# A change to a kernel

A Trainium2 kernel in raw Bass. Each change is traced through the code before it is run; then its result is given, and at the end why.

## The inputs

The reference program's inputs, by name, type and shape:

~~~text
x: float32 [4, 512, 512]
fside_BxS2xS2_0: float32 [4, 512, 512]
ctx_1024: float32 [4, 512, 256]
L0_attn_q_weight: float32 [512, 512]
L0_attn_k_weight: float32 [512, 512]
L0_attn_v_weight: float32 [512, 512]
L0_attn_o_weight: float32 [512, 512]
L0_attn_q_bias: float32 [512]
L0_attn_k_bias: float32 [512]
L0_attn_v_bias: float32 [512]
L0_attn_o_bias: float32 [512]
L0_ffn_router_w: float32 [8, 512]
L0_ffn_w1: float32 [2048, 512]
L0_ffn_b1: float32 [2048]
L0_ffn_w2: float32 [512, 2048]
L0_ffn_b2: float32 [512]
~~~

## The kernel

This version passes the check below. Parts that the changes do not touch are left out, as marked.

~~~python
from contextlib import ExitStack
import concourse.bass as bass
from concourse import mybir
F32, BF16, F16, U32 = mybir.dt.float32, mybir.dt.bfloat16, mybir.dt.float16, mybir.dt.uint32
ALU, ACT, AX = mybir.AluOpType, mybir.ActivationFunctionType, mybir.AxisListType
RMAX = bass.bass_isa.ReduceOp.max
P = 128
B, S, D = 4, 512, 512
T = B * S
NT = T // P
CT = D // P
HEADS, DH = 32, 16
CHUNK = 64
NC = T // CHUNK
# ... lines 15 to 42 left out
class Own:
    def __init__(self, eng, sem):
        self.eng, self.sem, self.n = eng, sem, 0
    def __call__(self, ins):
        self.n += 1
        ins.then_inc(self.sem, 1)
        self.eng.wait_ge(self.sem, self.n)
def decoder_kernel(nc, x, fside, ctxw, wq, wk, wv, wo, wt, brows, router, w1, b1, w2, b2, out):
    ctx = ExitStack()
    with ctx:
        def sb(name, shape, dt=F32):
            return ctx.enter_context(nc.sbuf_tensor(name, shape, dt))
        def sem(name):
            return ctx.enter_context(nc.semaphore(name))
# ... lines 57 to 138 left out
        SWV, SWO = sb("SWV", [P, D]), sb("SWO", [P, D])
        identf, ones = sb("identf", [P, P]), sb("ones", [P, P])
# ... lines 141 to 147 left out
        sw, swi, wamax = sb("sw", [P, 4, CT]), sb("swi", [P, 4, CT]), sb("wamax", [P, CT])
        brow = sb("brow", [4, D])
        hot = sb("hot", [P, S], BF16)
        PARTS = 3 * NC // B
        COMB, GROUP = HB[0:8, 0, 0:64].bitcast(BF16), HB[0:4, 0, 128:256]
        small = {n: sb(n, [P, CT * NC]) for n in ("mx", "mn", "cbias", "cmax", "ind", "pw", "inv", "pws", "sc")}
        tm, tmaxb, s0, s0i = sb("tm", [P, NC]), sb("tmaxb", [P, NC]), sb("s0", [P, NC]), sb("s0i", [P, NC])
        s0col = sb("s0col", [P, NT])
        top_bits = sb("top_bits", [P, NC], U32)
        AQ = sb("AQ", [P, 2, CT, NC])
        CBY = HB[:, 0:3]
        NM = SWV[:, 144:144 + 16 * RING].rearrange("p (r n) -> p r n", r=RING)
        identh = SWV[:, 208:272].bitcast(F16)
# ... lines 161 to 165 left out
        bound, bounds, qk_scale = sb("bound", [P, 4]), sb("bounds", [P, 4]), sb("qk_scale", [P, 4])
        lr, ls, lsi = sb("lr", [P, CT]), sb("ls", [P, CT]), sb("lsi", [P, CT])
        roots = small["mx"][:, 2 * CT:4 * CT].rearrange("p (a i) -> p a i", a=2)
        lmax = small["mx"][:, 0:2 * CT].rearrange("p (a i) -> p a i", a=2)
        lsc = [small["sc"][:, 2 * CT * c:2 * CT * (c + 1)].rearrange("p (a i) -> p a i", a=2) for c in range(2)]
        lin = [small["inv"][:, 2 * CT * c:2 * CT * (c + 1)].rearrange("p (a i) -> p a i", a=2) for c in range(2)]
        at = [0]
# ... lines 173 to 195 left out
        same = route(E)
# ... lines 197 to 211 left out
        fsum = small["cmax"][:, 0:3]
        fsumb = small["cmax"][:, 15:16]
        spare = small["cmax"][:, 16:17]
        ftop = small["cmax"][:, 3:6]
        froot = small["cmax"][:, 6:8]
        fbound = small["cmax"][:, 8:10]
        fw = small["cmax"][:, 10:12]
        fback1, fhid, fback2 = (small["cmax"][:, n:n + 1] for n in (12, 13, 14))
# ... lines 220 to 223 left out
        QKS = [dram(f"{n}_split", [3, NI, 2 * DH, 2, S], F16) for n in "qk"]
        PICKS = [[slab[4][0:4, lo + P * n:lo + P * n + P] for n in range(3)] for lo in (6144, 5888)]
        CBX = [t.rearrange("p (c r) -> p c r", c=CT) for t in (slab[3][:, 7680:8192], slab[4][:, 5376:5888])]
        CBT = small["mn"][:, :].rearrange("p (c n) -> p c n", c=CT)
        RDEN = dram("reciprocals", [NI * GH, S])
        BCN = B * CT * (S // CHUNK)
        def bc(ap):
            return ap.unsqueeze(2).broadcast_to([P, ap.shape[1], CHUNK])
# ... lines 232 to 235 left out
        def over_channels(ap):
            return ap[:, :].rearrange("p (b c n) -> p c b n", b=B, c=CT)
        Q_HALF, Q_DVE, Q_ACT = 64, 92, 36
        PASSES = ("bias", "round", "back")
        def quantised(lo, hi):
            a = slab[1][:, CHUNK * lo:CHUNK * hi]
            return a, by_chunk(a)
        x_in = [sem(f"x_in{b}") for b in range(B)]
        w_in = [sem(f"w_in{m}") for m in range(4)]
        b_in, wt_in, dgi_ready, hot_ready, swi_ready, swi_out = (
            sem(n) for n in ("b_in", "wt_in", "dgi_ready", "hot_ready", "swi_ready", "swi_out"))
        hot_mm, dgo_ready = sem("hot_mm"), sem("dgo_ready")
        dve_own, pool_own = sem("dve_own"), sem("pool_own")
        consts = sem("consts")
        sw_ready, w_scaled, wi_ready, wb_tr, wb_out = (
            sem(n) for n in ("sw_ready", "w_scaled", "wi_ready", "wb_tr", "wb_out"))
        ve_ready, rstd_ready, rows_ready, rows_tr, rows_out = (
            sem(n) for n in ("ve_ready", "rstd_ready", "rows_ready", "rows_tr", "rows_out"))
        tm_ready, tmax_ready, qs_ready, q_dve, q_act, q_step = (
            sem(n) for n in ("tm_ready", "tmax_ready", "qs_ready", "q_dve", "q_act", "q_step"))
        qb_ready = sem("qb_ready")
# ... lines 257 to 264 stand in the diff
        s_ready, s_free, ms_ready, mt_ready, mt_copied = (
            sem(n) for n in ("s_ready", "s_free", "ms_ready", "mt_ready", "mt_copied"))
        mrow_in = [sem("mrow_in0"), sem("mrow_in1")]
        st_ready, probs, vst_ready, pv_done, cx_copied = (
            sem(n) for n in ("st_ready", "probs", "vst_ready", "pv_done", "cx_copied"))
        cx_out = [sem("cx_out0"), sem("cx_out1")]
        den_in, rden_out = sem("den_in"), sem("rden_out")
        rb_in = [sem("rb_in0"), sem("rb_in1")]
        rd_ready, rb_mm = sem("rd_ready"), sem("rb_mm")
        norm_done = sem("norm_done")
        o_mm, o_scaled, x1_done, x1_pool = (sem(n) for n in ("o_mm", "o_scaled", "x1_done", "x1_pool"))
        lw_in = [sem(f"lw_in{n}") for n in range(4)]
        l_xabs, l_wabs, l_h2, l_max, l_maxt, l_ratio, l_root, l_roots, l_row, l_xs, l_scale, l_xq, l_wq, l_qt, l_rowt, l_out = (
            sem("l_" + n) for n in ("xabs", "wabs", "h2", "max", "maxt", "ratio", "root", "roots", "row", "xs", "scale", "xq", "wq", "qt",
                                    "rowt", "out"))
        l_wmax, l_mm, l_h, l_silu = sem("l_wmax"), sem("l_mm"), sem("l_h"), sem("l_silu")
        x2_done, x2_out, w1_in, w2_in, b12_in, rw_in = (
            sem(n) for n in ("x2_done", "x2_out", "w1_in", "w2_in", "b12_in", "rw_in"))
        lgt_ready, logit_tr, wt_out, rwt_ready, logit_mm, lg_ready, lg_exp = (
            sem(n) for n in ("lgt_ready", "logit_tr", "wt_out", "rwt_ready", "logit_mm", "lg_ready", "lg_exp"))
        oh_ready, cum_ready, any_ready, rank_ready, place_ready, slot_mm, same_ready, tot_mm, tot_ready = (
            sem(n) for n in ("oh_ready", "cum_ready", "any_ready", "rank_ready", "place_ready", "slot_mm", "same_ready",
                             "tot_mm", "tot_ready"))
        sid_ready = sem("sid_ready")
        xg_in = [sem(f"xg_in{t}") for t in range(ST)]
        sq_ready, b1_ready, f_mm, f_sum, f_top, f_scales, wt_lo, x_lo, gelu_done, hid_lo = (
            sem(n) for n in ("sq_ready", "b1_ready", "f_mm", "f_sum", "f_top", "f_scales", "wt_lo", "x_lo", "gelu_done", "hid_lo"))
        f1_mm, gelu_out, f2_mm, y_ready, y_out = (sem(n) for n in ("f1_mm", "gelu_out", "f2_mm", "y_ready", "y_out"))
# ... lines 293 to 323 left out
        def early_pairs(u):
            first = sum(PAIRS_AT[:u])
            return list(enumerate(EARLY_PAIRS))[first:first + PAIRS_AT[u]]
# ... lines 327 to 338 left out
        def _(sp):
# ... lines 340 to 356 left out
            def load_qk(i, r):
                for a in range(2):
                    for m, dst in enumerate((QP, KP)):
                        src = QKS[m][:, bass.ds(i, 1), DH * a:DH * a + DH].rearrange("s i j h q -> j (s i) (h q)")
                        sp.dma_start(dst[LOW * a:LOW * a + MROW, r].rearrange("p h q -> p (h q)"),
                                     src).then_inc(qk_in[r], 16)
            def store_split(u):
                sp.wait_ge(qk_l, u + 1)
                half, m, o = u // 8, u % 2, u % 8 // 2
                for slot, part in enumerate((Q_PARTS, K_PARTS)[m]):
# ... lines 367 to 373 left out
            for u in range(NT):
# ... lines 375 to 377 left out
                if u == 2:
                    sp.wait_ge(kp_ready, 2)
# ... lines 380 to 383 left out
                if u == 7:
                    sp.wait_ge(kp_ready, RING)
# ... lines 386 to 390 left out
            def send_context(i, r):
# ... lines 392 to 394 left out
                den = CXS[DH:P:32, r % 2]
                if last:
                    sp.dma_start(DENS_F[16 * (r % 2):16 * (r % 2) + 16], den).then_inc(den_in, 16)
                for h in range(GH):
                    p0 = 64 * (r % 2) + DH * h
                    dst = CTX[p0:p0 + DH, g] if isinstance(i, int) else slab[1][p0:p0 + DH, bass.ds((i - r % 2) * (S // 2), S)]
                    sp.dma_start(dst, CXS[32 * h:32 * h + DH, r % 2]).then_inc(cx_out[r % 2], 16)
# ... lines 402 to 408 left out
            def load_reciprocals(i, slot):
# ... lines 410 to 412 left out
                sp.dma_start(RB[:, slot], rows.unsqueeze(1).broadcast_to([ROWS_F, DH, S])).then_inc(rb_in[slot], 16)
# ... lines 414 to 440 left out
            sp.dma_start(b2row, b2.unsqueeze(0).broadcast_to([P, D])).then_inc(b12_in, 16)
            sp.wait_ge(x2_done, 3)
            sp.dma_start(WRAW1, w1.rearrange("(c p) f -> p c f", p=P)).then_inc(w1_in, 16)
            for k, b in enumerate((0, 2, 1, 3)):
# ... lines 445 to 450 left out
        def _(pool):
            own = Own(pool, pool_own)
            own(nc.gpsimd.memset(identf[:, :], 0.0))
            nc.gpsimd.affine_select(out=identf[:, :], in_=identf[:, :], compare_op=ALU.not_equal, fill=1.0, base=0,
# ... lines 455 to 460 left out
            nc.gpsimd.memset(rnd[:, 1:2], -ROUND).then_inc(consts, 1)
            def diagonal(dst, scale, signal):
                nc.gpsimd.tensor_tensor(dst.rearrange("p (o q) -> p o q", q=P),
                                        identf[:, :].unsqueeze(1).broadcast_to([P, CT, P]),
                                        scale.unsqueeze(2).broadcast_to([P, CT, P]), ALU.mult).then_inc(signal, 1)
            def weight_diagonals(m):
                pool.wait_ge(sw_ready, m + 1)
                diagonal(DGI[:, m], swi[:, m], dgi_ready)
                if m == 3:
                    diagonal(DGS[:, 0], sw[:, m], dg_ready)
            own(nc.gpsimd.memset(below[:, :], -1.0))
            nc.gpsimd.affine_select(out=below[:, :], in_=below[:, :], compare_op=ALU.is_ge, fill=0.0, base=-1,
                                    pattern=[[-1, 2]], channel_multiplier=1).then_inc(consts, 1)
            def inv_std(lo, hi, k):
                pool.wait_ge(ve_ready, k)
                r, v, h = (by_chain(a[:, :])[:, :, lo:hi] for a in (rstd, ve, half))
                nc.gpsimd.tensor_tensor(r, v, h, ALU.pow).then_inc(rstd_ready, 1)
# ... lines 478 to 483 stand in the diff
            inv_std(0, 2, 1)
            pool.wait_ge(bound_ready, 1)
            nc.gpsimd.partition_all_reduce(bounds[:, :], bound[:, :], P, RMAX).then_inc(bounds_ready, 1)
            weight_diagonals(2)
            weight_diagonals(3)
            quantise(1)
            for u in range(NT):
                pool.wait_ge(qk_h, u + 1)
                nc.gpsimd.tensor_tensor(SPLIT[:, u % 3, 1], XF[u % 3], SPLIT[:, u % 3, 0], ALU.subtract).then_inc(qk_l, 1)
            pool.wait_ge(v_scaled, NT)
            own(nc.gpsimd.memset(VST[:, :, :, :, DH:32], 1.0))
            nc.gpsimd.tensor_copy(SWX.rearrange("p (b c k) -> p b c k", b=B, k=2),
                                  sw[:, 2].unsqueeze(1).unsqueeze(3).broadcast_to([P, B, CT, 2])).then_inc(norm_done, NORM_FREE)
            pool.wait_ge(norm_done, NORM_FREE)
            def normalise(i, slot):
                pool.wait_ge(rb_in[slot], (i - 1 - 2 * slot) * 4)
                for c in cx_out:
                    pool.wait_ge(c, (i - 3) * 40)
                spread, part = RB[:, slot], slab[1][:, bass.ds((i - 5) * (S // 2), S)]
                nc.gpsimd.tensor_tensor(spread, spread, SWX[:, bass.ds(i - 5, 1)].broadcast_to([P, S]), ALU.mult).then_inc(norm_done, 1)
                pool.wait_ge(norm_done, i)
                nc.gpsimd.tensor_tensor(part, part, spread, ALU.mult).then_inc(norm_done, 1)
            def body(i, r):
                wait(pool, pv_done, KB * (i - 1))
                src = slab[4][:, bass.ds(i * (KB * 64), KB * 64)].rearrange("p (k h j) -> p k h j", k=KB, h=GH)
                for k in range(KB):
                    ins = nc.gpsimd.tensor_copy(VST[:, r % 2, k, :, 0:DH], src[:, k])
# ... lines 511 to 513 left out
                if isinstance(i, int) and i == EARLY:
                    for q in range(4):
                        ins = nc.gpsimd.tensor_copy(SPREAD_F[:, q].rearrange("p (r j) -> p r j", j=DH),
                                                    identf[0:32, q:32:4].unsqueeze(2).broadcast_to([32, ROWS_F, DH]))
# ... lines 518 to 523 left out
            for n, t in enumerate(POOL_TILES):
# ... lines 525 to 561 left out
            for h in range(2):
                own(nc.gpsimd.tensor_copy(later[:, h].rearrange("p (t e) -> p t e", e=E),
                                          same.unsqueeze(1).broadcast_to([P, 2 * NT, E])))
# ... lines 565 to 570 left out
            def root_of_norm(k):
                pool.wait_ge(f_sum, k + 1)
                nc.gpsimd.tensor_tensor(froot[:, k:k + 1], froot[:, k:k + 1], half[:, 0:1], ALU.pow).then_inc(f_top, 1)
            root_of_norm(0)
            pool.wait_ge(sid_ready, 2)
            pool.wait_ge(x2_out, 16 * B)
            rows = out.rearrange("b s d -> (b s) d")
            for t in range(ST):
                nc.gpsimd.indirect_dma_start(XG[:, t], None, rows, bass.IndirectOffsetOnAxis(src[:, t:t + 1], 0),
                                             bounds_check=T - 1, oob_is_err=False).then_inc(xg_in[t], 16)
            root_of_norm(1)
            pool.wait_ge(sid_ready, 3)
            for t in range(ST):
                pool.wait_ge(y_ready, t + 1)
                nc.gpsimd.indirect_dma_start(rows, bass.IndirectOffsetOnAxis(sid[:, t:t + 1], 0), XG[:, t], None,
                                             bounds_check=T - 1, oob_is_err=False).then_inc(y_out, 16)
        @block.vector
        def _(dve):
# ... lines 589 to 594 stand in the diff
                own(nc.vector.tensor_scalar(sw[:, m], wamax[:, :], 1.0 / QMAX, 1e-9, ALU.mult, ALU.max))
                nc.vector.reciprocal(swi[:, m], sw[:, m]).then_inc(sw_ready, 1)
            def other_half_done(count):
                dve.wait_ge(x1_pool, count)
            def statistics(lo, hi):
                for t in range(lo, hi):
                    ins = nc.vector.bn_stats(stats[:, t], X[:, t])
                own(ins)
            def moments(lo, hi):
                for t in range(NT):
                    if lo <= t // KB % 2 < hi:
                        ins = nc.vector.bn_aggr(mv[:, t], stats[:, t])
                own(ins)
                nc.vector.tensor_scalar(by_chain(ve[:, :])[:, :, lo:hi], by_chain(mv[:, :, 1])[:, :, lo:hi], LN_EPS, None,
                                        ALU.add).then_inc(ve_ready, 1)
            def moments_of(b):
                for t in range(KB * b, KB * b + KB):
                    ins = nc.vector.bn_aggr(mv[:, t], stats[:, t])
# ... lines 613 to 615 left out
            def normal_rows(k, tiles, first=0):
                for n, t in enumerate(tiles, first):
# ... lines 618 to 621 left out
            def chunk_biases(lo, hi):
                mx, mn, sc, cbias = (small[n][:, lo:hi] for n in ("mx", "mn", "sc", "cbias"))
                own(nc.vector.tensor_tensor(sc, mx, mn, ALU.add))
                own(nc.vector.tensor_scalar(cbias, sc, 0.5, None, ALU.mult))
            def differences(lo, hi):
                _, v = quantised(lo, hi)
                own(nc.vector.tensor_tensor(v, v, bc(small["cbias"][:, lo:hi]), ALU.subtract))
            def extremes(b, first=0, count=CT):
# ... lines 630 to 632 left out
                nc.vector.tensor_reduce(small["mx"][:, lo:hi], v, AX.X, ALU.max)
                own(nc.vector.tensor_reduce(small["mn"][:, lo:hi], v, AX.X, ALU.min))
            def bound_of_scores():
                dve.wait_ge(b_in, 16)
                own(nc.vector.memset(bound[:, :], 0.0))
                own(nc.vector.tensor_reduce(bound[:, 0:2], sw[:, 0:2], AX.X, ALU.max))
                own(nc.vector.tensor_reduce(qk_scale[0:4, 0:1], brow[:, :], AX.X, ALU.max, apply_absolute_value=True))
                nc.vector.tensor_scalar(bound[0:4, 2:4], identf[0:4, 0:2], qk_scale[0:4, 0:1], None,
                                        ALU.mult).then_inc(bound_ready, 1)
            def scales_of_scores():
                dve.wait_ge(bounds_ready, 1)
                own(nc.vector.scalar_tensor_tensor(bounds[:, 0:2], bounds[:, 0:2], QK_BOUND, bounds[:, 2:4], ALU.mult, ALU.add))
                nc.vector.scalar_tensor_tensor(qk_scale[:, 2:3], bounds[:, 0:1], QK_TOP ** -2.0, bounds[:, 1:2], ALU.mult,
                                               ALU.mult).then_inc(scale_ready, 1)
                own(nc.vector.reciprocal(bounds[:, 2:4], bounds[:, 0:2]))
                own(nc.vector.tensor_scalar(qk_scale[:, 0:2], bounds[:, 2:4], QK_TOP, None, ALU.mult))
            def chunk_bias_parts(k, ps, scale, part, first=0):
                y = CBY[:, first:first + part.shape[1]]
                dve.wait_ge(cb_ready, k)
                own(nc.vector.tensor_tensor(y, ps, scale, ALU.mult))
                for g in range(2):
                    own(nc.vector.tensor_copy(part, y))
                    ins = nc.vector.scalar_tensor_tensor(part if g else y, part, below[:, g:g + 1], y, ALU.mult, ALU.add)
# ... lines 656 to 669 stand in the diff
                if u >= 3:
                    dve.wait_ge(qk_l, u - 2)
                ps = PS[:, qk_banks(u):qk_banks(u) + 2].rearrange("p a (n k) -> p (a n) k", k=CHUNK)
                nc.vector.tensor_tensor(by_chunk(XF[u % 3]), ps, bc(AQ[:, m, o, 16 * half:16 * half + 16]),
                                        ALU.mult).then_inc(qk_scaled, 1)
            def quantise(k, bias_parts):
                s = small
                flat = {n: s[n][:, :] for n in s}
                def each_tile(ap):
                    return ap[:, :].rearrange("p (b n) -> p b n", b=B).unsqueeze(2).broadcast_to([P, B, CT, NC // B])
                def four(ap):
                    return ap[:, :].rearrange("p (b c n) -> p b c n", b=B, c=CT)
                def bits(name):
                    return s[name][:, :].bitcast(U32)
                chunk_biases(0, CT * NC)
                own(nc.vector.tensor_tensor(flat["mx"], flat["mx"], flat["cbias"], ALU.subtract))
                own(nc.vector.tensor_tensor(flat["mn"], flat["cbias"], flat["mn"], ALU.subtract))
                own(nc.vector.tensor_tensor(flat["cmax"], flat["mx"], flat["mn"], ALU.max))
                nc.vector.tensor_reduce(tm[:, :].rearrange("p (b n) -> p b n", b=B),
                                        s["cmax"][:, :].rearrange("p (b c n) -> p b n c", b=B, c=CT), AX.X,
                                        ALU.max).then_inc(tm_ready, 1)
                nc.vector.tensor_scalar(flat["ind"], flat["cbias"], -1.0, None, ALU.mult).then_inc(qb_ready, 1)
                own(nc.vector.tensor_scalar(bits("pw"), bits("cmax"), 23, None, ALU.logical_shift_right))
                own(nc.vector.tensor_scalar(bits("mx"), bits("cmax"), MANTISSA, None, ALU.bitwise_and))
                if k == 1:
                    scales_of_scores()
                dve.wait_ge(tmax_ready, k)
                if k == 1:
                    dve.wait_ge(wi_ready, 4)
# ... lines 699 to 715 stand in the diff
                own(nc.vector.tensor_tensor(four(s["sc"]), four(s["mx"]).bitcast(U32), each_tile(top_bits), ALU.is_gt))
                own(nc.vector.tensor_tensor(flat["sc"], flat["sc"], flat["inv"], ALU.add))
                own(nc.vector.tensor_scalar(flat["sc"], flat["sc"], -7.0, EXPONENT, ALU.max, ALU.mult))
                own(nc.vector.tensor_scalar(bits("inv"), flat["sc"], 127.0 * EXPONENT, None, ALU.add))
                own(nc.vector.tensor_scalar(tm[:, :], tmaxb[:, :], 1.0 / QMAX, None, ALU.mult))
                own(nc.vector.tensor_tensor(four(s["sc"]), four(s["inv"]), each_tile(tm), ALU.mult))
                own(nc.vector.tensor_scalar(flat["sc"], flat["sc"], 1e-9, None, ALU.max))
                own(nc.vector.reciprocal(flat["inv"], flat["sc"]))
                nc.vector.tensor_tensor(four(s["pws"]), four(s["sc"]), each_tile(s0i), ALU.mult).then_inc(qs_ready, 1)
                dve.wait_ge(qs_ready, k)
                def one_pass(kind, lo, hi):
                    part, v = quantised(lo, hi)
                    if kind == "bias":
                        differences(lo, hi)
                    whole = QTF[:, CHUNK * lo:CHUNK * hi]
                    if kind == "round":
                        own(nc.vector.tensor_tensor(by_chunk(whole.bitcast(I16)), v, bc(s["inv"][:, lo:hi]), ALU.mult))
                    if kind == "back":
                        nc.vector.tensor_tensor(by_chunk(whole), by_chunk(whole.bitcast(I16)), bc(s["pws"][:, lo:hi]),
# ... lines 735 to 747 stand in the diff
                    one_pass(kind, Q_HALF, Q_DVE)
            own(nc.vector.tensor_copy(COMB.rearrange("p (t j) -> p t j", j=8), identb[0:8, 0:8].unsqueeze(1).broadcast_to([8, 16, 8])))
            own(nc.vector.tensor_copy(GROUP.rearrange("p (b g j) -> p b g j", b=4, g=4),
                                      identf[0:4, 0:4].unsqueeze(1).unsqueeze(3).broadcast_to([4, 4, 4, 8])))
            dve.wait_ge(hot_mm, 2)
            nc.vector.tensor_copy(hot[:, :], PS[:, 7, :]).then_inc(hot_ready, 1)
            nc.vector.tensor_copy(below[:, :], PS[:, 6, 0:2]).then_inc(hot_ready, 1)
            for b in range(B):
                dve.wait_ge(x_in[b], 16)
                statistics(KB * b, KB * b + KB)
                if b < 2:
                    weight(b)
            bound_of_scores()
            moments(0, 2)
            weight(2)
            dve.wait_ge(rstd_ready, 1)
            normal_rows(1, range(NT))
            weight(3)
            for b in range(B):
                dve.wait_ge(rows_out, KB * (b + 1))
                extremes(b)
            def bias_parts():
                dve.wait_ge(swi_out, 1)
# ... lines 771 to 777 stand in the diff
                                        ALU.max, negate=True).then_inc(s_free, 1)
                if x == 7:
                    dve.wait_ge(s_free, 8 * j + 8)
                    nm = NM[:, ring].rearrange("p (a x) -> p a x", a=2)
                    wait(dve, mt_ready, j)
                    nc.vector.tensor_scalar(MS_PARTS[:, 0], nm, 1.0 / ROW_UNIT, None, ALU.mult).then_inc(ms_ready, 1)
                    dve.wait_ge(ms_ready, 2 * j + 1)
                    nc.vector.scalar_tensor_tensor(MS_PARTS[:, 1], nm, 1.0 / ROW_UNIT, MS_PARTS[:, 0], ALU.mult,
                                                   ALU.subtract).then_inc(ms_ready, 1)
            def turned_maxima(j, ring, bank):
                dve.wait_ge(mt_ready, j + 1)
                wait(dve, mrow_in[ring % 2], 16 * (j - ring % 2))
                nc.vector.tensor_copy(MT[:, ring % 2], PS[0:32, bank, 0:64].bitcast(F16)).then_inc(mt_copied, 1)
            for u in range(NT):
                if u >= len(PASSES):
                    scaled(u)
                early = early_pairs(u)
                for _, (j, x) in early[:1]:
# ... lines 796 to 833 left out
            nc.vector.scalar_tensor_tensor(final, final, sw[:, 2, CT - 1:CT], PS[:, 0], ALU.mult, ALU.mult).then_inc(norm_done, 2)
            dve.wait_ge(norm_done, normalised_tiles(B * CT))
            extremes(B - 1, CT - 1, 1)
            def bias_parts():
                dve.wait_ge(swi_out, 3)
                chunk_bias_parts(2, PS[:, 7:8], SWIO.unsqueeze(1), CBPO.unsqueeze(1))
# ... lines 840 to 844 left out
            for t in range(NT):
# ... lines 846 to 853 left out
                nc.vector.scalar_tensor_tensor(dst, PS[:, t % 4], s0col[:, t:t + 1], SWO[:, :],
# ... lines 855 to 894 left out
            def smooth(n):
                c, w = chain(n), width(n)
                for a, v in enumerate((xin(n), LW[c][layer(n)])):
                    dve.wait_ge(l_row, 2 * n + a + 1)
                    nc.vector.tensor_tensor(v, v, PS[:, 4 * c + 2 + a:4 * c + 3 + a, 0:w].broadcast_to([P, 4, w]),
# ... lines 900 to 927 left out
            def prepare(n):
                scaled_maxima(n)
                if n + 1 < LSTEPS:
                    weight_maxima(n + 1)
                ratio(n)
                both_roots(n)
            def meanwhile(n):
                if n == 0:
                    other_half_done(2 * KB)
                    statistics(3 * KB, 4 * KB)
                if n == 1:
                    moments(1, 2)
                if n in (2, 3):
                    second_norm(n + 2)
                if n in (4, 5):
                    finish(n - 2)
                if n == 5:
# ... lines 945 to 953 stand in the diff
                if n:
                    product(n - 1)
                steps_of_rounding(n)
                if n and n - 1 not in (2, 3):
                    finish(n - 1)
                if n + 1 < LSTEPS:
                    prepare(n + 1)
                meanwhile(n)
            dve.wait_ge(rstd_ready, 4)
            normal_rows(2, NORM2[0:4])
            nc.vector.tensor_reduce(same, identf[:, :].rearrange("p (k e) -> p e k", e=E), AX.X, ALU.add).then_inc(same_ready, 1)
            own(nc.vector.memset(RWT, 0.0))
            dve.wait_ge(rwt_ready, 1)
            nc.vector.tensor_copy(RWT[:, :, 0:E], PS[:, 3, 0:CT * E].rearrange("p (c e) -> p c e", e=E)).then_inc(rwt_ready, 1)
            statistics(KB, 2 * KB)
            moments_of(1)
            normal_rows(2, NORM2[4:6], 4)
# ... lines 971 to 987 left out
            for n, b in enumerate((0, 2, 1, 3)):
# ... lines 989 to 996 left out
            nc.vector.tensor_tensor(LG, LG, mxl.unsqueeze(2).broadcast_to([P, NT, E]), ALU.subtract).then_inc(lg_ready, 1)
# ... lines 998 to 1000 left out
            own(nc.vector.tensor_tensor(PR, PR, wgt.unsqueeze(2).broadcast_to([P, NT, E]), ALU.mult))
# ... lines 1002 to 1012 left out
            own(nc.vector.tensor_tensor(OH, iota8.unsqueeze(1).broadcast_to([P, 2 * NT, E]),
                                        idxf.rearrange("p k t -> p (k t)").unsqueeze(2).broadcast_to([P, 2 * NT, E]),
# ... lines 1015 to 1035 left out
            own(nc.vector.tensor_tensor(LG, iota8.unsqueeze(1).broadcast_to([P, NT, E]),
                                        tile.unsqueeze(2).broadcast_to([P, NT, E]), ALU.is_equal))
            nc.vector.tensor_tensor(TILE_META, LG.unsqueeze(3).broadcast_to([P, NT, E, RECORD]),
                                    META.unsqueeze(2).broadcast_to([P, NT, E, RECORD]), ALU.mult)
            for n in range(0, NT, 4):
                nc.vector.tensor_tensor(PLACE[:, n:n + 4], iotap.unsqueeze(1).broadcast_to([P, 4, P]),
                                        row[:, n:n + 4].unsqueeze(2).broadcast_to([P, 4, P]), ALU.is_equal
# ... lines 1043 to 1093 left out
                nc.vector.scalar_tensor_tensor(HID[h][:, 1, j], HB[:, n % 4], fhid, HID[h][:, 0, j], ALU.mult,
                                               ALU.subtract).then_inc(hid_lo, 1)
                if n in (6, 8, 10, 12):
                    low(n // 2 + 1)
            for t in range(ST):
                dve.wait_ge(f2_mm, t + 1)
                own(nc.vector.scalar_tensor_tensor(YR[:, t % 2], PS[:, 4 + t % 2], fback2, b2row, ALU.mult, ALU.add))
                nc.vector.scalar_tensor_tensor(XG[:, t], YR[:, t % 2], SMETA[:, t, 1:2], XG[:, t], ALU.mult,
                                               ALU.add).then_inc(y_ready, 1)
        @block.tensor
        def _(pe):
            pe.wait_ge(consts, 2)
            pe.wait_ge(dve_own, 1)
            def weight(m):
                pe.wait_ge(wi_ready, m + 1)
                pe.wait_ge(wb_out, m)
                for o in range(CT):
                    for i in range(CT):
# ... lines 1112 to 1118 stand in the diff
                             stop=True).then_inc(hot_mm, 1)
            nc.tensor.matmul(PS[:, 6, 0:2], GROUP, below[0:4, :], start=True, stop=True).then_inc(hot_mm, 1)
            pe.wait_ge(hot_ready, 2)
            def norm(k, count=NT, first=0):
                for t in range(first, count):
                    n = NT * (k - 1) + t
                    pe.wait_ge(rows_ready, n + 1)
                    banks = norm_banks(k)
                    if t >= banks:
                        pe.wait_ge(rows_out, n - banks + 1)
                        if k == 3:
                            pe.wait_ge(x_lo, t - 1)
                    for c in range(CT):
                        ins = nc.tensor.transpose(PS[:, norm_bank(k, t), P * c:P * c + P], HB[:, t % 4, P * c:P * c + P], identf[:, :])
                    ins.then_inc(rows_tr, 1)
            weight(0)
            weight(1)
            pe.wait_ge(wb_out, 2)
            norm(1)
            pe.wait_ge(rows_out, NT)
            weight(2)
            weight(3)
            pe.wait_ge(wb_out, 4)
            for m in range(3):
                pe.wait_ge(dgi_ready, m + 1)
                nc.tensor.matmul(PS[:, m, :], ones[:, :], DGI[:, m], start=True, stop=True).then_inc(swi_ready, 1)
# ... lines 1145 to 1151 stand in the diff
                        nc.tensor.matmul(PS[:, bank, :], CBX[k - 1][:, i], WT3[:, m, i] if m < 3 else WOT[:, i],
                                         start=i == 0, stop=False)
                    ins = nc.tensor.matmul(PS[:, bank, :], PICKS[k - 1][n], brow[:, :], start=False, stop=True)
                ins.then_inc(cb_ready, 1)
            pe.wait_ge(swi_out, 1)
            pe.wait_ge(wt_in, 64)
            pe.wait_ge(b_in, 16)
            pe.wait_ge(swi_out, 2)
            chunk_bias(1, 0, (4, 5, 7))
            pe.wait_ge(hot_ready, 2)
            pe.wait_ge(q_dve, 1)
            def score_pair(j, x, ring, bank):
                if x == 0:
                    pe.wait_ge(qk_in[ring], j * (64 // RING) + (64 - 64 // RING * ring))
                p, t = x // 4, x % 4
                for a in range(2):
                    rows = slice(LOW * a, LOW * a + MROW)
# ... lines 1169 to 1171 left out
            def turned_in(j, bank):
                pe.wait_ge(ms_ready, 2 * j + 2)
                nc.tensor.transpose(PS[0:32, bank, 0:64].bitcast(F16), MS, identh).then_inc(mt_ready, 1)
# ... lines 1175 to 1213 left out
                                 stop=True).then_inc(v_mm, 1)
            for q in range(2):
                projected(0, q)
            values(0)
            for q in range(2):
                projected(1, q)
            projected_bias(0)
            projected_bias(1)
            values_bias(0)
            values(1)
            values_bias(1)
            for u in range(2, NT):
                projected(u, 0)
                for n, (j, x) in early_pairs(u - 1)[1:]:
                    early_scores(n, j, x)
                projected(u, 1)
                projected_bias(u)
# ... lines 1231 to 1237 stand in the diff
                values_bias(u)
            pe.wait_ge(qk_scaled, NT)
            pe.wait_ge(v_scaled, NT)
            pe.wait_ge(s_free, len(EARLY_PAIRS))
            def turn_maxima_of(j, i):
                wait(pe, probs, 16 * i + TURN - 2)
                turned_in(j, STBANK[TURN % 3])
            def st_bank_free(i, t):
                n = st_turn(t) - 3
                if n < 0:
                    wait(pe, probs, 16 * (i - 1) + (14, 15, 13)[n + 3] + 1)
                elif n != TURN:
                    pe.wait_ge(probs, 16 * i + (n if n < TURN else n - 1) + 1)
                elif exists(i + 1):
                    pe.wait_ge(mt_copied, i + 2)
                else:
                    pe.wait_ge(probs, 16 * i + n - 2)
# ... lines 1255 to 1266 left out
            def body(i, r):
                if isinstance(i, int) and i == NI - 1:
                    pe.wait_ge(s_free, 8 * NI)
                for s, (k, p) in enumerate(ORDER):
# ... lines 1271 to 1315 left out
            def turn_maxima(n):
# ... lines 1317 to 1319 left out
                for a, m, ready in ((1, LWM[c], l_wmax), (0, LXM[c], l_max)):
                    pe.wait_ge(ready, n + 1)
                    for i in range(width(n) // P):
                        ins = nc.tensor.transpose(PS[:, 4 * c + a, P * i:P * i + P], m[:, P * i:P * i + P], identf[:, :])
                ins.then_inc(l_maxt, 1)
            def in_every_row(bank, column):
                return nc.tensor.matmul(bank, column.broadcast_to([P, P]), identf[:, :], start=True, stop=True)
# ... lines 1327 to 1333 left out
            def turn(n, k):
# ... lines 1335 to 1338 left out
                for t in range(4):
                    pe.wait_ge((l_xq, l_wq)[k], 4 * n + t + 1)
                    for i in range(width(n) // P):
                        ins = nc.tensor.transpose(ps[:, S * i + P * t:S * i + P * t + P],
                                                  (LXQ, LWQ)[k][c][layer(n)][:, t, P * i:P * i + P].bitcast(F16), identh)
# ... lines 1344 to 1346 left out
            for n in range(LSTEPS):
# ... lines 1348 to 1354 left out
                if not more:
                    pe.wait_ge(rw_in, 16)
                    for i in range(CT):
                        ins = nc.tensor.transpose(PS[:, 3, E * i:E * i + E], RWRAW[0:E, P * i:P * i + P], identf[0:E, 0:E])
# ... lines 1359 to 1389 left out
            for b in range(B):
                ins = nc.tensor.transpose(PS[:, 0, P * b:P * b + P], LGT[:, P * b:P * b + P], identf[:, :])
# ... lines 1392 to 1404 left out
            for h in range(2):
                ins = nc.tensor.matmul(PS[:, 5, 0:2 * NT * E], totals[:, h:h + 1].broadcast_to([P, P]), later[:, h], start=False,
# ... lines 1407 to 1412 left out
            nc.tensor.matmul(PS[:, 7, 0:NT], rank_totals[0:NT, 0:1].broadcast_to([NT, P]), strict[0:NT], start=False,
# ... lines 1414 to 1451 left out
        def _(act):
# ... lines 1453 to 1458 left out
            def norm(k, tiles, first=0):
                for n, t in enumerate(tiles, first):
# ... lines 1461 to 1472 left out
            def quantise(k):
                lo, hi = Q_DVE, Q_DVE + Q_ACT
                act.wait_ge(qb_ready, k)
                for q in range(lo, hi):
                    part, _ = quantised(q, q + 1)
                    nc.scalar.activation(part, part, ACT.Identity, bias=small["ind"][:, q:q + 1]).then_inc(q_step, 1)
# ... lines 1479 to 1481 left out
                for q in range(lo, hi):
                    part, _ = quantised(q, q + 1)
                    nc.scalar.activation(QTF[:, CHUNK * q:CHUNK * q + CHUNK].bitcast(I16), part, ACT.Copy,
                                         scale=small["inv"][:, q:q + 1]).then_inc(q_step, 1)
                count_q[0] += hi - lo
                act.wait_ge(q_step, count_q[0])
                for q in range(lo, hi):
                    part = QTF[:, CHUNK * q:CHUNK * q + CHUNK]
                    ins = nc.scalar.activation(part, part.bitcast(I16), ACT.Copy, scale=small["pws"][:, q:q + 1])
                ins.then_inc(q_act, 1)
            count_q = [0]
            act.wait_ge(consts, 3)
            round_weight(0)
            round_weight(1)
            weight(0)
            weight(1)
            norm(1, range(NT))
            round_weight(2)
            round_weight(3)
            weight(2)
            weight(3)
            act.wait_ge(swi_ready, 3)
            nc.scalar.activation(SWI, PS[:, 0:3], ACT.Copy).then_inc(swi_out, 1)
            act.wait_ge(swrow_ready, 1)
# ... lines 1506 to 1511 stand in the diff
            def unit_rows(r):
                nc.scalar.activation(KP[:, r].rearrange("p h q -> p (h q)"), ones[:, 0:1].broadcast_to([P, 2 * S]), ACT.Copy,
                                     scale=ROW_UNIT).then_inc(kp_ready, 1)
            for u in range(2):
                value_copy(u)
            for u in range(NT):
                act.wait_ge(qk_scaled, u + 1)
                if u >= 3:
                    act.wait_ge(split_out[u % 3], 48 * (u // 3))
                nc.scalar.activation(SPLIT[:, u % 3, 0], XF[u % 3], ACT.Copy).then_inc(qk_h, 1)
                if u >= 2:
                    value_copy(u)
                if 1 <= u <= RING:
                    unit_rows(u - 1)
            act.wait_ge(scale_ready, 1)
            score_scale = act.alloc_register("score_scale")
            act.load(score_scale, qk_scale[0:1, 2:3].bitcast(mybir.dt.int32))
# ... lines 1529 to 1634 left out
def kernel(**inputs):
# ... lines 1636 to 1642 left out
    def by_position(a):
        a = _np.asarray(a)
        return a.reshape((CT, 2, 2, 2, DH) + a.shape[1:]).swapaxes(3, 4).reshape(a.shape)
# ... lines 1646 to 1660 left out
~~~

## The check

Each version is built for the chip and then run in the instruction-level simulator with its race detector on. The run must end, and the outputs must be finite and agree with the reference within bounds. A version can fail by a data race, a semaphore race, a deadlock, NaN or inf, wrong values, a read of memory that it has not written, or a refusal by the build. The simulator fills memory that was never written with NaN and refuses most reads of bytes that still belong to an earlier tile.

## Change 1, to the kernel above

~~~diff
--- before.py
+++ after.py
@@ -257,8 +257,8 @@
         cbt_ready, dg_ready, swrow_ready, cb_ready, cbp_ready, ab_ready = (
             sem(n) for n in ("cbt_ready", "dg_ready", "swrow_ready", "cb_ready", "cbp_ready", "ab_ready"))
         qk_mm, qk_scaled, qk_h, qk_l = (sem(n) for n in ("qk_mm", "qk_scaled", "qk_h", "qk_l"))
-        bound_ready, bounds_ready, scale_ready, kp_ready, identh_ready = (
-            sem(n) for n in ("bound_ready", "bounds_ready", "scale_ready", "kp_ready", "identh_ready"))
+        bound_ready, bounds_ready, scale_ready, kp_ready, cbt_scaled = (
+            sem(n) for n in ("bound_ready", "bounds_ready", "scale_ready", "kp_ready", "cbt_scaled"))
         split_out = [sem(f"split_out{r}") for r in range(3)]
         v_mm, v_scaled = sem("v_mm"), sem("v_scaled")
         qk_in = [sem(f"qk_in{r}") for r in range(RING)]
@@ -478,6 +478,31 @@
             def quantise(k):
                 pool.wait_ge(tm_ready, k)
                 nc.gpsimd.partition_all_reduce(tmaxb[:, :], tm[:, :], P, RMAX).then_inc(tmax_ready, 1)
+                pool.wait_ge(cbt_scaled, k)
+                nc.gpsimd.tensor_copy(CBX[k - 1].rearrange("p c (b g n) -> p (c b) g n", b=B, g=4),
+                                      small["mn"][:, :].rearrange("p (c n) -> p c n", n=NC // B).unsqueeze(2).broadcast_to(
+                                          [P, CT * B, 4, NC // B])).then_inc(cbt_ready, 1)
+                for n, m in enumerate(((0, 1, 2), (3,))[k - 1]):
+                    ins = nc.gpsimd.tensor_scalar(PICKS[k - 1][n].rearrange("p (b g n) -> p b g n", b=B, g=4),
+                                                  s0i[0:4, :].rearrange("p (b n) -> p b n", b=B).unsqueeze(2).broadcast_to(
+                                                      [4, B, 4, NC // B]), identf[0:4, m:m + 1], None, ALU.mult)
+                ins.then_inc(cbt_ready, 1)
+                pool.wait_ge(cbt_ready, 2 * k)
+                for u in range(2):
+                    ins = nc.gpsimd.tensor_copy(s0col[64 * u:64 * u + 64, :],
+                                                s0[64 * u:64 * u + 64, :].rearrange("p (t u) -> p u t", u=2)[:, u])
+                if k == 1:
+                    own(ins)
+                    projection_scales()
+                else:
+                    ins.then_inc(ab_ready, 1)
+            def projection_scales():
+                for m in range(2):
+                    ins = nc.gpsimd.tensor_tensor(AQ[:, m], s0[:, :].unsqueeze(1).broadcast_to([P, CT, NC]),
+                                                  sw[:, m].unsqueeze(2).broadcast_to([P, CT, NC]), ALU.mult)
+                own(ins)
+                own(nc.gpsimd.tensor_scalar(AQ[:, 0], AQ[:, 0], qk_scale[:, 0:1], DH ** -0.5, ALU.mult, ALU.mult))
+                nc.gpsimd.tensor_scalar(AQ[:, 1], AQ[:, 1], qk_scale[:, 1:2], None, ALU.mult).then_inc(ab_ready, 1)
             pool.wait_ge(consts, 3)
             weight_diagonals(0)
             weight_diagonals(1)
@@ -589,6 +614,7 @@
             own = Own(dve, dve_own)
             dve.wait_ge(consts, 1)
             own(nc.vector.tensor_copy(identb[:, :], identf[:, :]))
+            own(nc.vector.tensor_copy(identh, identf[:, :]))
             def weight(m):
                 dve.wait_ge(w_in[m], 16)
                 own(nc.vector.tensor_reduce(wamax[:, :], WR[:, m % 2], AX.X, ALU.max, apply_absolute_value=True))
@@ -656,14 +682,6 @@
                     if g == 0:
                         own(ins)
                 ins.then_inc(cbp_ready, 1)
-            def projection_scales():
-                for m in range(2):
-                    ins = nc.vector.tensor_tensor(AQ[:, m], s0[:, :].unsqueeze(1).broadcast_to([P, CT, NC]),
-                                                  sw[:, m].unsqueeze(2).broadcast_to([P, CT, NC]), ALU.mult)
-                own(ins)
-                nc.vector.tensor_scalar(AQ[:, 0], AQ[:, 0], qk_scale[:, 0:1], DH ** -0.5, ALU.mult, ALU.mult).then_inc(ab_ready, 1)
-                nc.vector.tensor_scalar(AQ[:, 1], AQ[:, 1], qk_scale[:, 1:2], None, ALU.mult).then_inc(ab_ready, 1)
-                dve.wait_ge(ab_ready, 2)
             def scaled(u):
                 half, m, o = u // 8, u % 2, u % 8 // 2
                 dve.wait_ge(qk_mm, u + 1)
@@ -699,17 +717,9 @@
                 own(nc.vector.tensor_scalar(s0[:, :], tmaxb[:, :], 1.0 / QMAX, None, ALU.mult))
                 own(nc.vector.tensor_scalar(s0[:, :], s0[:, :], 1e-9, None, ALU.max))
                 own(nc.vector.reciprocal(s0i[:, :], s0[:, :]))
-                own(nc.vector.tensor_tensor(flat["mn"].rearrange("p (c b n) -> p c b n", b=B, c=CT), over_channels(s["cbias"]),
-                                            s0i[:, :].rearrange("p (b n) -> p b n", b=B).unsqueeze(1).broadcast_to(
-                                                [P, CT, B, NC // B]), ALU.mult))
-                nc.vector.tensor_copy(CBX[k - 1].rearrange("p c (b g n) -> p (c b) g n", b=B, g=4),
-                                      flat["mn"].rearrange("p (c n) -> p c n", n=NC // B).unsqueeze(2).broadcast_to(
-                                          [P, CT * B, 4, NC // B]))
-                for n, m in enumerate(((0, 1, 2), (3,))[k - 1]):
-                    ins = nc.vector.tensor_scalar(PICKS[k - 1][n].rearrange("p (b g n) -> p b g n", b=B, g=4),
-                                                  s0i[0:4, :].rearrange("p (b n) -> p b n", b=B).unsqueeze(2).broadcast_to(
-                                                      [4, B, 4, NC // B]), identf[0:4, m:m + 1], None, ALU.mult)
-                ins.then_inc(cbt_ready, 1)
+                nc.vector.tensor_tensor(flat["mn"].rearrange("p (c b n) -> p c b n", b=B, c=CT), over_channels(s["cbias"]),
+                                        s0i[:, :].rearrange("p (b n) -> p b n", b=B).unsqueeze(1).broadcast_to(
+                                            [P, CT, B, NC // B]), ALU.mult).then_inc(cbt_scaled, 1)
                 own(nc.vector.tensor_scalar(tm[:, :].bitcast(U32), tmaxb[:, :].bitcast(U32), 23, None, ALU.logical_shift_right))
                 own(nc.vector.tensor_scalar(top_bits[:, :], tmaxb[:, :].bitcast(U32), MANTISSA, None, ALU.bitwise_and))
                 own(nc.vector.tensor_tensor(four(s["inv"]), four(s["pw"]).bitcast(U32), each_tile(tm).bitcast(U32), ALU.subtract))
@@ -735,13 +745,8 @@
                                                 ALU.mult).then_inc(q_dve, 1)
                 for kind in PASSES[k - 1:]:
                     one_pass(kind, 0, Q_HALF)
-                for u in range(2):
-                    ins = nc.vector.tensor_copy(s0col[64 * u:64 * u + 64, :],
-                                                s0[64 * u:64 * u + 64, :].rearrange("p (t u) -> p u t", u=2)[:, u])
-                    own(ins)
                 bias_parts()
-                if k == 1:
-                    projection_scales()
+                dve.wait_ge(ab_ready, k)
                 for u, kind in enumerate(PASSES):
                     if k == 1:
                         scaled(u)
@@ -771,7 +776,6 @@
                 chunk_bias_parts(1, PS[:, 4:6], SWI[:, 0:2], CBP[:, 0:2])
                 chunk_bias_parts(1, PS[:, 7:8], SWI[:, 2:3], CBP[:, 2:3], 2)
             quantise(1, bias_parts)
-            nc.vector.tensor_copy(identh, identf[:, :]).then_inc(identh_ready, 1)
             def maxima_of_pair(j, x, ring, bank):
                 dve.wait_ge(s_ready, 8 * j + x + 1)
                 nc.vector.tensor_reduce(NM[:, ring].rearrange("p (a x) -> p a x", a=2)[:, :, x], PS[:, bank:bank + 2, :], AX.X,
@@ -945,9 +949,9 @@
                     moments(0, 1)
             weight_maxima(0)
             second_norm(0)
-            prepare(0)
             other_half_done(KB)
             statistics(KB, 2 * KB)
+            prepare(0)
             second_norm(1)
             for n in range(LSTEPS):
                 smooth(n)
@@ -1112,7 +1116,7 @@
                         ins = nc.tensor.transpose(WTRB[:, i, P * o:P * o + P], WI[:, m % 2, o, P * i:P * i + P], identb[:, :])
                 ins.then_inc(wb_tr, 1)
             pe.wait_ge(consts, 4)
-            pe.wait_ge(dve_own, 3)
+            pe.wait_ge(dve_own, 4)
             nc.tensor.matmul(PS[:, 7, :].rearrange("p (j c) -> p j c", c=CHUNK),
                              COMB,
                              identb[0:8, 0:8].unsqueeze(2).broadcast_to([8, 8, CHUNK]), start=True,
@@ -1145,7 +1149,7 @@
             pe.wait_ge(dg_ready, 1)
             nc.tensor.matmul(PS[:, 4, :], ones[:, :], DGS[:, 0], start=True, stop=True).then_inc(swrow_ready, 1)
             def chunk_bias(k, first, banks):
-                pe.wait_ge(cbt_ready, k)
+                pe.wait_ge(cbt_ready, 2 * k)
                 for n, bank in enumerate(banks):
                     m = first + n
                     for i in range(CT):
@@ -1231,7 +1235,6 @@
                 for n, (j, x) in early_pairs(u)[:1]:
                     early_scores(n, j, x)
                 if u == TURN_AT:
-                    pe.wait_ge(identh_ready, 1)
                     pe.wait_ge(v_scaled, u)
                     turned_in(0, TURN_BANK)
                 values(u)
@@ -1506,6 +1509,8 @@
             nc.scalar.activation(SWO[:, :], PS[:, 4], ACT.Copy).then_inc(swi_out, 1)
             quantise(1)
             def value_copy(u):
+                if u == 0:
+                    act.wait_ge(ab_ready, 1)
                 act.wait_ge(v_mm, u + 1)
                 nc.scalar.activation(V[:, u // KB, :, u % KB], PS[:, 6 + u % 2].rearrange("p (g c) -> p g c", g=NG), ACT.Copy,
                                      scale=s0col[:, u:u + 1]).then_inc(v_scaled, 1)
~~~

### Trace

1. The hunks, in order.
- Semaphores: `identh_ready` goes, `cbt_scaled` comes.
- Pool `quantise(k)` gains CBX, PICKS, `s0col`, and for k=1 AQ. It uses `cbt_scaled`, `cbt_ready`, `ab_ready` and `pool_own`.
- The DVE start gains the `identh` copy.
- DVE loses `projection_scales`, the CBX/PICKS writes and the `s0col` copies. Its `mn` product now increments `cbt_scaled`, and it waits `ab_ready, k`.
- The late `identh` copy is removed.
- `prepare(0)` moves behind `other_half_done(KB)` and `statistics(KB, 2 * KB)`.
- PE: `dve_own` 3 becomes 4, `cbt_ready` k becomes 2k, and the `identh_ready` wait goes.
- ACT: `value_copy(0)` waits `ab_ready, 1`.

2. Semaphore declaration. The printed uses of `identh_ready` were one increment and one wait, and both are removed. `cbt_scaled` has one incrementing engine (DVE) and one waiting engine (Pool). The tuple still unpacks five names.

3. Are the shapes of Pool's copies right? NC = 2048/64 = 32 and NC//B = 8. CBX viewed as (c b) g n is 16 x 4 x 8 = 512 elements. `small["mn"]` has 128 columns, which gives 16 x 8, broadcast over 4. PICKS is [4, 128] = 4 x 4 x 8. `s0` split as (t u) with u=2 gives t=16, matching `s0col[..., 16]`. AQ[:, m] is [P, 4, 32]. All operands are `sb` tensors or slab views, and none is PSUM. The Trainium skill's PSUM page bars GpSimd from PSUM only. The shapes and memories agree.

4. Does Pool see finished inputs? In k=1 DVE runs `own` on the `s0` and `s0i` writes, so each is awaited before the `mn` product. That product increments `cbt_scaled` to 1, and Pool waits for 1. `qk_scale[:, 0:2]` was written with `own` in `scales_of_scores()`, ahead of the tmax wait, so it is covered too. `sw[:, 0:2]` was awaited by `weight_diagonals(0)` and `(1)`, and `identf` by `pool.wait_ge(consts, 3)`. Nothing is read early.

5. Can Pool read its own unfinished output? GpSimd cores are not ordered among themselves by program order. The AQ products feed the AQ scalings, but `own(ins)` waits in between, and the operands are partition-aligned. AQ[:, 0] is scaled with `own`, then AQ[:, 1] raises `ab_ready`. CBX and PICKS go out with separate increments, and the last PICKS instruction carries the second. Three PICKS writes share one increment in k=1. All use partitions 0:4, one core, which takes its instructions in turn, so the last completion covers the first two.

6. The two `s0col` copies cover partitions 0:64 and 64:128 and only the second is signalled. Could cores 0-3 still be writing the first? By the GPSIMD page of the Trainium skill, an instruction completes only when all eight cores report, idle ones included, and each core reaches instruction N+1 only after its share of N. The second copy's completion therefore includes the first's. This closes.

7. Counting `cbt_ready`: k=1 gives 1 (CBX) and 2 (PICKS); k=2 gives 3 and 4. Pool and PE both wait 2 and then 4, which agrees. Counting `ab_ready`: k=1 gives 1 from AQ[:, 1]; k=2 gives 2 from `ins.then_inc(ab_ready, 1)`. DVE waits 1 and 2, and ACT waits 1. Only Pool increments either semaphore, so no count can be met by a foreign increment.

8. Is there a cycle in k=1? Pool waits `cbt_scaled` 1. Before that product DVE needs `bounds_ready` 1, `tmax_ready` 1 and `wi_ready` 4. Pool raises the first before `quantise(1)` and the second just before its wait. The third comes from ACT's weight rounding, whose printed call sits ahead of ACT's own `quantise(1)`. DVE then goes to `bias_parts()`, needing `cb_ready` from PE, which needs `cbt_ready` 2 from Pool. Pool has no further wait on DVE before `ab_ready` 1. No cycle.

9. In k=2, `tmax_ready` precedes the wait on `cbt_scaled` 2, and the same chain ends in `ab_ready` 2. Pool's `quantise(2)` call site is left out.

10. Could DVE overwrite something Pool still reads? `mn` is next written by `extremes` in the second phase, `s0` and `s0i` in k=2. DVE passes `dve.wait_ge(ab_ready, k)` before any of them, and the `mn` reads precede `ab_ready` on Pool. Printed DVE work between the product and that wait writes `tm`, `top_bits`, `inv`, `sc` and `pws`, none of which Pool still reads. `tmaxb` is only read there.

11. Who reads `s0col` and AQ? ACT `value_copy(0)` waits `ab_ready` 1, and later values of u follow in queue order. `scaled(0)` stands behind DVE's wait. The k=2 rewrite of `s0col` on Pool follows its `pool.wait_ge(v_scaled, NT)`, so all 16 `value_copy` reads are over. DVE reads it with `SWO` only after `ab_ready` 2.

12. DVE owned count at the start: `identb` 1, `identh` 2, COMB 3, GROUP 4. PE's wait of 4 therefore still covers GROUP, and its earlier wait of 1 still covers `identb`. `identh` sits in SWV columns 208:272, 128 fp16 values. NM occupies 144:208 when RING is 4. SWI is filled from three banks, 1536 values, and cannot be SWV; SWO is a separate tensor. Does anything overwrite 208:272 before `turned_in`? No printed line does. Lines 161 to 165 are left out and might place other names in SWV.

13. Removed `identh_ready`: PE's wait of `dve_own` 4 precedes every `turned_in` and `turn`, so the bytes are complete for both.

14. Late move. DVE now waits `x1_pool` KB before `prepare(0)`. Could Pool need something from `prepare(0)`, such as `l_ratio`, before its KB-th tile? Pool's lines 525 to 561 are left out, so that order cannot be read. The printed loop `for n, t in enumerate(POOL_TILES)` begins ahead of them. `statistics` writes `stats` tiles KB..2KB and waits on its own result; `prepare(0)` names no `stats` in the printed lines. The question stays as residual risk.

15. Weighing. No fault is certain on the printed lines. The riskiest new access is Pool's read of `mn`, `s0` and `qk_scale` together with its writes of AQ and `s0col`. It is closed by `pool.wait_ge(cbt_scaled, k)` on one side and `dve.wait_ge(ab_ready, k)` and `act.wait_ge(ab_ready, 1)` on the other. What remains is a deadlock through the moved `prepare(0)`, or an overlap with the early `identh`, both resting on lines left out. The forecast is a pass.

Verdict before the run: it passes the check (chance of passing: 77 in 100).

### Result

The version passed the check. It also gave the right result on a Trainium2 chip.

## Why change 1 passed

A near version failed with a data race:

~~~text
RaceCondition: Serialization hazard (Pool instruction with Q7 core 4 reading SBUF partitions 64-79 then Pool instruction with Q7 core 0 reading SBUF partitions 64-79): the earlier instruction is Pool instruction #27 and engine Pool is only synchronized with Pool instructions through #26 when the current instruction issues; two Q7 cores both reading, or both writing, the same 16 SBUF partitions at the same time can corrupt data and hang the Pool engine (seen on trn2 hardware). Make the Pool engine wait for the earlier instruction's completion before it issues the current one.
Earlier instruction:
[cut]
~~~

From that version to this one:

~~~diff
--- before.py
+++ after.py
@@ -488,4 +488,5 @@
                                                       [4, B, 4, NC // B]), identf[0:4, m:m + 1], None, ALU.mult)
                 ins.then_inc(cbt_ready, 1)
+                pool.wait_ge(cbt_ready, 2 * k)
                 for u in range(2):
                     ins = nc.gpsimd.tensor_copy(s0col[64 * u:64 * u + 64, :],
~~~

The place most easily broken is the second `s0col` copy, `s0[64 * u:64 * u + 64, :]` with u=1, which starts at partition 64. By the message's rule, with cores counted from the operand's start partition, core 0 reads partitions 64-79 there. In an instruction that starts at partition 0 over 128 partitions, core 4 reads them. The CBX copy out of `small["mn"]` is such an instruction.

`pool.wait_ge(cbt_ready, 2 * k)` keeps the two apart. CBX gives the odd count and the last PICKS instruction the even one, so at 2 or 4 the CBX copy is complete before either `s0col` copy issues.

The near version lacks only that line, and its run stopped with core 4 then core 0 reading partitions 64-79, synchronised through #26 but not #27. The message does not name the pair. #27 is likely the CBX copy: `partition_all_reduce` is already ordered through `tmax_ready`, DVE and `cbt_scaled`, while PICKS covers four partitions and the u=0 copy 64, so neither puts core 4 on 64-79.

After the copies, `own(ins)` guards the k=1 return to operands starting at partition 0. The near version on a chip: not run.

The trace in hindsight. No step decided it. Step 7 recounted the new wait correctly but treated it as bookkeeping. Step 6 looked at the two `s0col` copies against each other, where cores 0-3 do both in turn, and not at the full-height copy before them, where cores 4-7 take partitions 64-127. Step 15 named the read of `mn`, `s0` and `qk_scale` as riskiest.

Step 10 is false where it lists what DVE "writes `tm`, `top_bits`, `inv`, `sc` and `pws`": the printed code also writes `v`, `QTF`, CBY and CBP there, none of them an input of Pool.

Steps 12 and 14 rested on left-out lines. The pass settles that `identh` survives and that the moved `prepare(0)` does not deadlock in this version.

To carry over. When a Pool compute instruction whose operand starts at a nonzero partition follows one starting elsewhere, count the Q7 cores from each start. If different cores read, or write, the same 16 partitions, look for a Pool wait on the earlier instruction's completion, even where the two share no data.
